# A change to a kernel

A Trainium2 kernel in raw Bass. Each change is traced through the code before it is run; then its result is given, and at the end why.

## The inputs

The reference program's inputs, by name, type and shape:

~~~text
x: float32 [1, 128, 256]
ctx_1024: float32 [1, 12544, 256]
mask_BxS2_bk1: bool [1, 12544]
mask_BxS2_ff1: float32 [1, 12544]
mask_BxSxS2_ik1: int32 [1, 128, 12544]
L0_xattn_w_kv: float32 [256, 2048]
L0_xattn_w_q: float32 [256, 1024]
L0_xattn_w_out1: float32 [1024, 256]
L0_xattn_w_out2: float32 [256, 256]
L0_xattn_gamma: float32 [256]
L0_attn_decay_logit: float32 []
L0_attn_out_scale: float32 []
L0_attn_q_scale: float32 [256]
L0_attn_k_scale: float32 [256]
L0_ffn_router_w: float32 [16, 256]
L0_ffn_router_bias: float32 [16]
L0_ffn_bank_mag: float32 [16, 256, 512]
L0_ffn_bank_freq: float32 [16, 256, 512]
L0_ffn_bank_phase: float32 [16, 512]
L0_ffn_bank_down: float32 [16, 512, 256]
L0_ffn_norm_w: float32 [256]
L1_xattn_Wq: float32 [256, 512]
L1_xattn_Wkv: float32 [256, 1024]
L1_xattn_Wo: float32 [512, 256]
L1_xattn_ln_x_g: float32 [256]
L1_xattn_ln_x_b: float32 [256]
L1_xattn_ln_l_g: float32 [256]
L1_xattn_ln_l_b: float32 [256]
L1_xattn_ln_o_g: float32 [256]
L1_xattn_ln_o_b: float32 [256]
L1_attn_ln_g: float32 [256]
L1_attn_ln_b: float32 [256]
L1_attn_mh_g: float32 [8, 64]
L1_attn_mh_b: float32 [8, 64]
L1_attn_W_up_l: float32 [512, 256]
L1_attn_b_up_l: float32 [512]
L1_attn_W_up_r: float32 [512, 256]
L1_attn_b_up_r: float32 [512]
L1_attn_W_down: float32 [256, 512]
L1_attn_b_down: float32 [256]
L1_attn_conv_w: float32 [4]
L1_attn_conv_b: float32 []
L1_attn_W_skip: float32 [512, 512]
L1_attn_b_skip: float32 [512]
L1_attn_W_i: float32 [8, 512]
L1_attn_b_i: float32 [8]
L1_attn_W_f: float32 [8, 512]
L1_attn_b_f: float32 [8]
L1_attn_W_o: float32 [512, 512]
L1_attn_b_o: float32 [512]
L1_attn_W_q: float32 [512, 512]
L1_attn_b_q: float32 [512]
L1_attn_W_k: float32 [512, 512]
L1_attn_b_k: float32 [512]
L1_attn_W_v: float32 [512, 512]
L1_attn_b_v: float32 [512]
L1_ffn_wr: float32 [256]
L1_ffn_br: float32 []
L1_ffn_W1: float32 [8, 256, 1024]
L1_ffn_b1: float32 [8, 1024]
L1_ffn_W2: float32 [8, 1024, 256]
L1_ffn_b2: float32 [8, 256]
L2_xattn_wq: float32 [256, 256]
L2_xattn_wk: float32 [256, 256]
L2_xattn_wv: float32 [256, 256]
L2_xattn_ln_gamma: float32 [256]
L2_xattn_ln_beta: float32 [256]
L2_xattn_dense_w: float32 [256, 256]
L2_xattn_dense_b: float32 [256]
L2_attn_W_qkv: float32 [256, 768]
L2_attn_W_o: float32 [256, 256]
L2_ffn_gate_w: float32 [8, 256]
L2_ffn_fc1_w: float32 [8, 1024, 256]
L2_ffn_fc1_b: float32 [8, 1, 1024]
L2_ffn_fc2_w: float32 [8, 1024, 256]
L2_ffn_fc2_b: float32 [8, 1, 256]
L3_attn_Wq: float32 [256, 256]
L3_attn_bq: float32 [256]
L3_attn_Wk: float32 [256, 256]
L3_attn_bk: float32 [256]
L3_attn_Wv: float32 [256, 256]
L3_attn_bv: float32 [256]
L3_attn_Wo: float32 [256, 256]
L3_attn_bo: float32 [256]
L3_ffn_g_info: float32 [12, 2, 256]
L3_ffn_W_qkv: float32 [256, 768]
L3_ffn_W_proj: float32 [256, 256]
L3_ffn_b_proj: float32 [256]
~~~

## The kernel

This version passes the check below. Parts that the changes do not touch are left out, as marked.

~~~python
from contextlib import ExitStack
import concourse.bass as bass
from concourse import mybir
ALU = mybir.AluOpType
ACT = mybir.ActivationFunctionType
AX = mybir.AxisListType
F32 = mybir.dt.float32
I32 = mybir.dt.int32
F32R = mybir.dt.float32r
T = 128
D = 256
DC = D // 128
S2 = 12544
CH = 896
CT = CH // 128
# ... lines 16 to 59 left out
    def sem(self, name):
        if name not in self.sems:
            self.sems[name] = self.nc.alloc_semaphore(f"{self.name}_{name}")
        return self.sems[name]
# ... lines 64 to 69 left out
def linker(eng, sem, base=0):
    count = [0]
    def link(ins):
        count[0] += 1
        ins.then_inc(sem, 1)
        eng.wait_ge(sem, base + count[0])
    link.count = count
    return link
def dve_moments(dve, link, src, st, mv, eps, done):
    link(dve.bn_stats(st, src))
    link(dve.bn_aggr(mv[:, 0:2], st))
    dve.tensor_scalar(mv[:, 1:2], mv[:, 1:2], eps, None, ALU.add).then_inc(done, 1)
def dve_rsqrt(dve, link, r, root, var):
    link(dve.reciprocal(r, root))
    link(dve.tensor_tensor(root, r, r, ALU.mult))
# ... lines 85 to 93 stand in the diff
        self.s, self.x, self.ident, self.ps = s, x, ident, ps
        self.st, self.mv = s.sb("x_st", [128, 6]), s.sb("x_mv", [128, 4])
        self.xn, self.xnT = s.sb("xn", [128, D]), s.sb("xnT", [128, DC, T])
# ... lines 97 to 104 stand in the diff
        s = self.s
        act.wait_ge(s.sem("x_var"), 1)
        act.activation(self.mv[:, 2:3], self.mv[:, 1:2], ACT.Sqrt).then_inc(s.sem("x_std"), 1)
    def pe(self, pe):
        s = self.s
        pe.wait_ge(s.sem("xn"), 1)
        for c in range(DC):
            mm = pe.transpose(self.ps[:, c * 128:(c + 1) * 128], self.xn[:, c * 128:(c + 1) * 128], self.ident[:, :])
        mm.then_inc(s.sem("xnT_ps"), 1)
def cols(ps, c=DC):
    return ps[:, 0:c * 128].rearrange("p (c t) -> p c t", c=c)
def finish(eng, ins, sem, n=1):
    ins.then_inc(sem, 1)
    eng.wait_ge(sem, n)
def pe_transposes(pe, ps, src, ident, n=DC):
    for c in range(n):
        mm = pe.transpose(ps[:, c * 128:(c + 1) * 128], src[:, c * 128:(c + 1) * 128], ident[:, :])
    return mm
def pe_dense(pe, out, lhsT, rhs, n=DC):
    for c in range(n):
        mm = pe.matmul(out, lhsT(c), rhs(c), start=(c == 0), stop=(c == n - 1))
# ... lines 126 to 132 stand in the diff
        self.keysT_dram, self.mask_dram, self.tail, self.parts_dram = keysT_dram, mask_dram, tail, parts_dram
        self.side, self.norm_dram = side, norm_dram
        self.P, self.E = H // 2, H * self.HD
        self.N = NCH + (1 if tail is not None else 0)
        self.M = self.P * self.N
        E, P = self.E, self.P
        self.raw = s.sb("raw", [128, DC, CH])
        self.ctx = [s.sb(f"ctx_{i}", [128, 2, DC, CH], F32R) for i in ("high", "low")]
        self.wk = [s.sb(f"wk_{i}", [128, DC, E], F32R) for i in ("high", "low")]
        self.wv = [s.sb(f"wv_{i}", [128, DC, E], F32R) for i in ("high", "low")]
        self.q = [s.sb(f"q_{i}", [128, P, T], F32R) for i in ("high", "low")]
        self.k = [s.sb(f"k_{i}", [128, 2, CH], F32R) for i in ("high", "low")]
        self.v = s.sb("v", [128, 2, CT, 512])
        self.wo = s.sb("wo", [128, P, D]) if side is None else side.late_weights(P)
# ... lines 147 to 150 left out
        self.wq_raw, self.wk_raw, self.wv_raw = (v[:, 0:DC * E].rearrange("p (c e) -> p c e", c=DC) for v in places)
# ... lines 152 to 166 left out
            self.tail_parts = [s.sb(f"tail_{i}", [128, DC, T], F32R) for i in ("high", "low")]
        self.ps_s = [s.ps(f"s{i}", 2) for i in range(2)]
# ... lines 169 to 172 left out
        for u in range(self.M // 4):
            n, e = divmod(u, P // 4)
            steps = range(4 * u - 2, 4 * u + 2) if u else range(2)
            mine = [(n, t, e) for t in range(self.tiles(n))]
# ... lines 177 to 194 left out
        self.before = {use: uses[i - 2] for i, use in enumerate(uses) if i >= 2}
# ... lines 196 to 211 left out
        return m < self.M and m % self.P == self.P - 1
    def wait(self, eng, name, count):
        if count > 0:
            eng.wait_ge(self.s.sem(name), count)
# ... lines 216 to 223 stand in the diff
        s = self.s
        for n in range(NCH):
            self.wait(sp, "c_low", 2 * n)
            if n > 0:
                self.sp_raw(sp, n)
            if n > 0 and self.norm_dram is not None:
                self.sp_norm(sp, n)
            if self.mask_dram is not None:
                self.wait(sp, "bias", n)
                sp.dma_start(self.raw_mask[:, :], self.mask_dram[n * CH:(n + 1) * CH].partition_broadcast(128)).then_inc(s.sem("mask_in"), 16)
            if self.parts_dram is not None and n > 0:
                self.sp_save(sp, n - 1)
            if self.side is not None and n != 1:
                self.side.sp_rows(sp, max(n - 1, 0))
            if self.side is None and n == 0:
# ... lines 239 to 245 left out
    def sp_raw(self, sp, n):
        sp.dma_start(self.raw[:, :, :], self.keysT_dram[:, :, n * CH:(n + 1) * CH]).then_inc(self.s.sem("raw_in"), 16)
    def sp_norm(self, sp, n):
        for name, dst, src in (("mean", self.mean, self.norm_dram[0]), ("rstd", self.rstd, self.norm_dram[1])):
            sp.dma_start(dst[:, :], src[n * CH:(n + 1) * CH].partition_broadcast(128)).then_inc(self.s.sem(name + "_in"), 16)
    def sp_out(self, sp):
        sp.dma_start(self.wo[:, :, :], self.A[self.prefix + "wo"]).then_inc(self.s.sem("wo_in"), 16)
# ... lines 253 to 258 left out
    def pe_queries(self, pe, nxT, nxT_sem):
# ... lines 260 to 262 left out
        for g in range(self.P // 4):
# ... lines 264 to 266 left out
            mm.then_inc(s.sem("q_ps"), 1)
    def pe_slot(self, pe, *use):
        if use in self.before:
            kind, i, half = self.before[use]
            if kind == "k":
                pe.wait_ge(self.s.sem("k_low"), self.k_count(i, half))
# ... lines 273 to 275 left out
                pe.wait_ge(self.s.sem("side"), i + 1)
            elif kind == "sum":
                pe.wait_ge(self.s.sem("summed"), i + 1)
            else:
                pe.wait_ge(self.s.sem(f"p{kind}{half}"), i + 1)
        return self.ps_kv[self.slot[use]]
    def pe_keys(self, pe, m, i):
        s = self.s
        n, pr = divmod(m, self.P)
# ... lines 285 to 290 left out
        high, low = self.parts(n)
# ... lines 292 to 296 left out
    def pe_group(self, pe, use):
        s = self.s
        if use[0] == "v":
            n, t, e = self.groups[use[1]]
            weights, done = [w[:, :, e * 512:(e + 1) * 512] for w in self.wv], s.sem("v_ps")
        else:
            n, t = divmod(use[1], CT)
            weights, done = [w[:, :, :] for w in self.side.w], s.sem("side_ps")
# ... lines 305 to 309 left out
        high, low = self.parts(n)
# ... lines 311 to 314 left out
        mm.then_inc(done, 1)
    def pe_scores(self, pe, m):
        s = self.s
        n, pr = divmod(m, self.P)
        pe.wait_ge(s.sem("k_low"), self.k_all(m))
        pe.wait_ge(s.sem("q_lows"), self.P // 4)
        for a in range(2):
            self.wait(pe, f"max{a}", m)
        for i, (lo, width) in enumerate(self.halves(n)):
            for j, (q, k) in enumerate(((0, 0), (1, 0), (0, 1))):
                for a in range(2):
                    half = slice(64 * a, 64 * a + 64)
# ... lines 327 to 356 left out
    def pe_values(self, pe, m):
        s = self.s
        n, pr = divmod(m, self.P)
# ... lines 360 to 374 left out
    def pe(self, pe):
        s = self.s
        pe.wait_ge(s.sem("w_low"), 1)
        for i in range(2):
            self.pe_keys(pe, 0, i)
        for m in range(self.M + 2):
# ... lines 381 to 391 left out
            if m == 0:
                pe.wait_ge(s.sem("w_low"), 2 if self.side is None else 3)
# ... lines 394 to 397 left out
    def act_context(self, act, n):
# ... lines 399 to 405 left out
        for c in range(DC):
            if self.norm_dram is not None:
                act.wait_ge(s.sem(f"normed{c}"), n + 1)
            act.activation(self.ctx[0][:, n % 2, c, :], self.raw[:, c, :], ACT.Copy).then_inc(s.sem("c_high"), 1)
    def act_keys(self, act, m, i):
# ... lines 411 to 413 left out
        act.activation(self.k[0][:, m % 2, lo:lo + width], self.ps_kv[self.slot["k", m, i]][:, 0:width],
                       ACT.Copy).then_inc(s.sem("k_high"), 1)
    def act_group(self, act, use):
# ... lines 417 to 426 left out
        act.activation(self.v[:, u % 2, t, :], ps[:, :], ACT.Copy).then_inc(s.sem("v"), 1)
    def act_exp(self, act, m, a):
        s = self.s
        n, pr = divmod(m, self.P)
# ... lines 431 to 435 left out
        self.wait(act, "l", m - self.RING + 1)
        act.activation(self.p[:, (2 * m + a) % 4, 0:width], self.sm[:, a, 0:width], ACT.Exp, scale=-1.0,
                       bias=self.negm[:, n % 2, 2 * pr + a:2 * pr + a + 1],
                       accum_out=self.rs[:, m % self.RING, a:a + 1]).then_inc(s.sem(f"p{a}"), 1)
    def act_turned(self, act, m, a):
# ... lines 441 to 445 left out
        act.activation(self.pT[:, i % 4, 0:tiles, :], cols(self.turned_banks(m, a)[0], tiles),
                       ACT.Copy).then_inc(s.sem(f"pta{a}"), 1)
    def act_alpha(self, act, m):
        s = self.s
# ... lines 450 to 472 stand in the diff
            if m < self.M:
                self.act_exp(act, m, 0)
            if 0 < m <= self.M:
# ... lines 476 to 486 left out
    def dve_prepare(self, dve):
        s = self.s
        dve.memset(self.acc[:, :, :], 0.0).then_inc(s.sem("cleared"), 1)
        dve.memset(self.l[:, :], 0.0).then_inc(s.sem("cleared"), 1)
        dve.memset(self.far[:, :], -FAR).then_inc(s.sem("cleared"), 1)
# ... lines 492 to 508 stand in the diff
        dve.wait_ge(s.sem("k_high"), self.k_count(m, i))
        dve.tensor_tensor(self.k[1][:, m % 2, lo:lo + width], self.ps_kv[self.slot["k", m, i]][:, 0:width],
                          self.k[0][:, m % 2, lo:lo + width].bitcast(F32), ALU.subtract).then_inc(s.sem("k_low"), 1)
    def dve_max(self, dve, m, a):
        s = self.s
        n, pr = divmod(m, self.P)
        h, parts, width = 2 * pr + a, len(self.halves(n)), self.halves(n)[0][1]
# ... lines 516 to 519 left out
        if self.mask_dram is not None:
            dve.wait_ge(s.sem("bias"), n + 1)
        bias = self.bias[:, n % 2 if self.mask_dram is not None else 0, 0:parts * width]
# ... lines 523 to 526 left out
    def dve_diff(self, dve, m):
        s = self.s
        n, pr = divmod(m, self.P)
# ... lines 530 to 532 left out
        self.wait(dve, "alpha", m - self.RING + 1)
        old = self.negm[:, 1 - n % 2, hs] if n > 0 else self.far[:, :].to_broadcast([128, 2])
        dve.tensor_tensor(self.diff[:, m % self.RING, :], self.negm[:, n % 2, hs], old, ALU.subtract).then_inc(s.sem("diff"), 1)
    def dve_turned(self, dve, m, a):
        s = self.s
        i, n = 2 * m + a, m // self.P
        if self.tiles(n) > 4:
# ... lines 540 to 543 left out
            dve.tensor_copy(self.pT[:, i % 4, 4:CT, :], cols(self.turned_banks(m, a)[1], CT - 4)).then_inc(s.sem(f"ptb{a}"), 1)
# ... lines 545 to 549 left out
    def dve_acc(self, dve, m):
        s = self.s
        pr = m % self.P
# ... lines 553 to 555 left out
        for a in range(2):
            mine = self.acc[:, 2 * pr + a, :]
            dve.scalar_tensor_tensor(out=mine, in0=mine, scalar=self.alpha[:, m % self.RING, a:a + 1],
                                     in1=self.ps_o[:, 64 * a:64 * a + 64],
                                     op0=ALU.mult, op1=ALU.add).then_inc(s.sem("acc"), 1)
    def dve(self, dve):
# ... lines 562 to 567 stand in the diff
                self.side.dve_summed(dve, n, self.ps_kv[self.slot["sum", n, 0]])
            for i in range(self.parts_of(m + 1)):
                self.dve_keys(dve, m + 1, i)
            if m < self.M:
# ... lines 572 to 588 left out
        dve.reciprocal(self.l[:, :], self.l[:, :]).then_inc(s.sem("inverse"), 1)
        dve.wait_ge(s.sem("inverse"), 1)
        dve.tensor_tensor(self.acc[:, :, :], self.acc[:, :, :], add_cols(self.l[:, :], self.HD), ALU.mult).then_inc(s.sem("attended"), 1)
    def norm_part(self, eng, n, c):
# ... lines 593 to 598 left out
        eng.tensor_tensor(part, part, self.mean[:, :], ALU.subtract).then_inc(s.sem(f"centered{c}"), 1)
# ... lines 600 to 606 left out
    def pool_context(self, pool, n):
        s = self.s
        for c in range(DC):
            pool.wait_ge(s.sem("c_high"), 2 * n + c + 1)
            pool.tensor_tensor(self.ctx[1][:, n % 2, c, :], self.raw[:, c, :], self.ctx[0][:, n % 2, c, :].bitcast(F32),
                               ALU.subtract).then_inc(s.sem("c_low"), 1)
    def pool_bias(self, pool, n):
# ... lines 614 to 616 left out
        if n < NCH:
            pool.wait_ge(s.sem("mask_in"), (n + 1) * 16)
            pool.tensor_scalar(self.bias[:, n % 2, :], self.raw_mask[:, :], 1.0, -FAR, ALU.subtract, ALU.mult).then_inc(s.sem("bias"), 1)
        else:
            pool.memset(self.bias[:, n % 2, 0:T], 0.0).then_inc(s.sem("bias"), 1)
    def pool(self, pool):
        s = self.s
        if self.norm_dram is not None:
            self.norm_part(pool, 0, 0)
        self.pool_context(pool, 0)
        if self.mask_dram is not None:
            self.pool_bias(pool, 0)
        if self.norm_dram is not None:
            self.pool_norm(pool, 1)
        if self.tail is not None:
            pool.wait_ge(s.sem("tail_high"), 1)
            pool.tensor_tensor(self.tail_parts[1][:, :, :], self.tail, self.tail_parts[0][:, :, :].bitcast(F32),
                               ALU.subtract).then_inc(s.sem("tail_low"), 1)
        if self.side is not None:
            self.side.pool_start(pool)
        pool.wait_ge(s.sem("cleared"), 3)
# ... lines 638 to 643 stand in the diff
                pool.wait_ge(s.sem(f"p{a}"), m + 1)
            pool.wait_ge(s.sem("l_scaled"), m + 1)
            pool.tensor_tensor(self.l[:, hs], self.l[:, hs], self.rs[:, r, :], ALU.add).then_inc(s.sem("l"), 1)
            if pr == 0:
                if n + 1 < NCH:
                    self.pool_context(pool, n + 1)
                if n + 1 < self.N and self.mask_dram is not None:
# ... lines 651 to 658 stand in the diff
        pe.wait_ge(s.sem("attended"), 1)
        for pr in range(P):
            mm = pe.transpose(self.ps_s[pr // 4][:, 0, (pr % 4) * T:(pr % 4 + 1) * T],
                              self.acc[:, 2 * pr:2 * pr + 2, :].rearrange("p h e -> p (h e)"), self.ident[:, :])
            if pr % 4 == 3:
# ... lines 664 to 666 left out
        for pr in range(P):
            mm = pe.matmul(ps[:, 0:D], flat[:, pr, :], self.wo[:, pr, :], start=(pr == 0), stop=(pr == P - 1))
        mm.then_inc(s.sem("out_ps"), 1)
    def dve_outputs(self, dve):
        s, P = self.s, self.P
        flat = self.pT[:, :, :, :].rearrange("p b t k -> p (b t) k")
        for g in range(P // 4):
            dve.wait_ge(s.sem("attT_ps"), g + 1)
            dve.tensor_copy(flat[:, 4 * g:4 * g + 4, :], cols(self.ps_s[g][:, 0, :], 4)).then_inc(s.sem("attT"), 1)
class ContextSide:
    W = 258
    def __init__(self, s, A):
        self.s, self.A = s, A
        self.w = [s.sb(f"side_{i}", [128, DC, 512], F32R) for i in ("high", "low")]
        self.rows = s.sb("rows", [128, CT, D])
        self.kv = s.sb("side_kv", [128, CT, 2 * self.W])
        self.g, self.b = s.sb("side_g", [128, D]), s.sb("side_b", [128, D])
        self.masks = s.sb("side_masks", [128, NCH * CT, 2])
        self.st, self.mv = s.sb("side_st", [128, CT, 2, 6]), s.sb("side_mv", [128, CT, 2, 2])
        self.var, self.half, self.r = (s.sb("side_" + n, [128, CT, 2]) for n in ("var", "half", "r"))
        self.scale, self.shift = s.sb("side_scale", [128, CT, 2]), s.sb("side_shift", [128, CT, 2])
# ... lines 688 to 691 left out
    def wait(self, eng, name, count):
        if count > 0:
            eng.wait_ge(self.s.sem(name), count)
# ... lines 695 to 702 left out
    def sp_small(self, sp):
        s, A = self.s, self.A
        for dst, src in ((self.g, "L2_xattn_ln_gamma"), (self.b, "L2_xattn_ln_beta")):
            sp.dma_start(dst[:, :], A[src].partition_broadcast(128)).then_inc(s.sem("side_gb_in"), 16)
        sp.dma_start(self.beta[:, 0:NCH * CT], A["mask_ff1"]).then_inc(s.sem("side_mask_in"), 16)
    def act_in(self, act, i, ps):
# ... lines 709 to 712 left out
        act.activation(self.kv[:, t, :].rearrange("p (b e) -> p b e", b=2)[:, :, 0:D],
                       ps[:, :].rearrange("p (b e) -> p b e", b=2), ACT.Copy).then_inc(s.sem("side"), 1)
# ... lines 715 to 717 left out
    def dve_step(self, dve, n, pr):
        if pr > 0:
            self.dve_means(dve, n, range(2 * pr - 2, min(2 * pr, CT)))
        if pr < 4:
            for t in range(2 * pr, min(2 * pr + 2, CT)):
# ... lines 723 to 728 stand in the diff
        s = self.s
        dve.wait_ge(s.sem("side"), n * CT + t + 1)
        self.wait(dve, "side_mv", n * 2 * CT)
        dve.bn_stats(self.st[:, t, 0, :], self.k(t)).then_inc(s.sem("side_st"), 1)
        dve.bn_stats(self.st[:, t, 1, :], self.v(t)).then_inc(s.sem("side_st"), 1)
    def dve_means(self, dve, n, tiles):
        s = self.s
        for t in tiles:
            dve.wait_ge(s.sem("side_st"), 2 * (CT * n + t + 1))
            self.wait(dve, "side_v", n)
            for i in range(2):
                dve.bn_aggr(self.mv[:, t, i, :], self.st[:, t, i, :]).then_inc(s.sem("side_mv"), 1)
# ... lines 741 to 750 left out
        for _ in range(3):
# ... lines 752 to 754 left out
    def dve_scales(self, dve, n):
# ... lines 756 to 758 left out
        link = linker(dve, s.sem("side_steps"), 14 * n)
        link(dve.tensor_scalar(self.var[:, :, :], self.mv[:, :, :, 1], 1e-6, None, ALU.add))
        self.dve_inverse_root(dve, link, self.r[:, :, :], self.half[:, :, :], self.var[:, :, :])
        mine = slice(n * CT, (n + 1) * CT)
# ... lines 763 to 771 left out
    def dve_rows_end(self, dve):
# ... lines 773 to 775 left out
        link = linker(dve, s.sem("row_steps"))
        mean, var, half, r = (self.row_part(i) for i in range(4))
# ... lines 778 to 788 left out
    def dve_end(self, dve, link):
        s, kv = self.s, self.A["kv_sum"]
# ... lines 791 to 806 left out
    def pool_step(self, pool, n, pr):
        s = self.s
        if pr == 4:
            self.wait(pool, "sum_ps", n)
            for at in (D, self.W + D):
                pool.tensor_copy(self.kv[:, :, at:at + 2], self.masks[:, n * CT:(n + 1) * CT, :]).then_inc(s.sem("side_masks"), 1)
            pool.wait_ge(s.sem("side_scale"), n + 1)
            for t in range(CT):
                ins = pool.tensor_scalar(self.k(t), self.k(t), self.scale[:, t, 0:1], self.shift[:, t, 0:1], ALU.mult, ALU.add)
            ins.then_inc(s.sem("side_z"), 1)
            for t in range(CT):
                ins = pool.tensor_scalar(self.v(t), self.v(t), self.scale[:, t, 1:2], self.shift[:, t, 1:2], ALU.mult, ALU.add)
            ins.then_inc(s.sem("side_v"), 1)
            k = self.kv[:, :, 0:D]
            gain, shift = (v[:, :].unsqueeze(1).to_broadcast([128, CT, D]) for v in (self.g, self.b))
            pool.wait_ge(s.sem("side_z"), n + 1)
# ... lines 823 to 830 stand in the diff
        pe.wait_ge(s.sem("side_masks"), 2 * n + 2)
        pe.wait_ge(s.sem("side_k"), n + 1)
        for c in range(DC):
            for t in range(CT):
                mm = pe.matmul(ps[:, c * 130:(c + 1) * 130], self.kv[:, t, c * 128:(c + 1) * 128],
                               self.kv[:, t, D + c * 130:D + (c + 1) * 130], start=(t == 0), stop=(t == CT - 1))
        mm.then_inc(s.sem("sum_ps"), 1)
    def pe_stats(self, pe, ps, ident):
        s, NT = self.s, NCH * CT
        pe.wait_ge(s.sem("side_stats"), 1)
        for i, part in enumerate((0, 3)):
            mm = pe.transpose(ps[0:NT, i * 128:(i + 1) * 128], self.row_part(part), ident[:, :])
        mm.then_inc(s.sem("stats_ps"), 1)
    def act_stats(self, act, ps):
        s, NT = self.s, NCH * CT
        act.wait_ge(s.sem("stats_ps"), 1)
        act.activation(self.rows[0:NT, 2:3, :], ps[0:NT, 0:D].rearrange("p (a e) -> p a e", a=1), ACT.Copy).then_inc(s.sem("stats"), 1)
        act.wait_ge(s.sem("stats"), 1)
        for i, name in enumerate(("ctx_mean", "ctx_rstd")):
            act.dma_start(self.A[name].rearrange("(t k) -> t k", k=128), self.rows[0:NT, 2, i * 128:(i + 1) * 128]).then_inc(s.sem("stats_out"), 16)
class RowNorm:
    def __init__(self, s, name, eps):
        self.s, self.name, self.eps = s, name, eps
        self.st, self.mv = s.sb(name + "_st", [128, 6]), s.sb(name + "_mv", [128, 4])
# ... lines 855 to 862 stand in the diff
def load_rows(sp, s, A, rows):
    for name, dst, src in rows:
        sp.dma_start(dst[:, :], A[src].partition_broadcast(128)).then_inc(s.sem(name + "_in"), 16)
def stage_l0_xattn(nc, A, x, ident):
    H = 16
    with Stage(nc, "l0x", fast=2 * (2 * DC * CH + 2 * DC * H * 64 + H // 2 * T + 2 * CH + DC * 512)) as s:
        side = ContextSide(s, A)
        pa = ProjectedAttention(s, H, A, "L0_xattn_", ident, 0.125, A["ctxT"], parts_dram=(A["ctx_high"], A["ctx_low"]), side=side)
        wo2, gam = pa.raw[:, 0, 0:2 * D].rearrange("p (c e) -> p c e", c=DC), pa.raw[:, 1, 0:D]
        h1, y = pa.sm[:, 0, 0:D], pa.sm[:, 0, D:2 * D]
        h1T = pa.sm[:, 1, 0:D].rearrange("p (c t) -> p c t", c=DC)
        ps_a, ps_b = pa.ps_kv
        nx, ny = NormX(s, x, ident, ps_a), RowNorm(s, "y", 1e-5)
# ... lines 876 to 883 stand in the diff
            sp.dma_start(wo2, A["L0_xattn_w_out2"]).then_inc(s.sem("wo2_in"), 16)
            load_rows(sp, s, A, [("gamma", gam, "L0_xattn_gamma")])
            for j in range(2):
                sp.wait_ge(s.sem(f"saved{j}"), NCH // 2 * 32)
        @block.tensor
        def _(pe):
            nx.pe(pe)
            pa.pe_queries(pe, nx.xnT, s.sem("xnT"))
            pa.pe(pe)
            side.pe_stats(pe, pa.ps_ta, ident)
            pa.pe_outputs(pe, ps_a)
# ... lines 895 to 910 left out
        def _(dve):
# ... lines 912 to 921 left out
            dve.tensor_copy(h1T, cols(ps_b)).then_inc(s.sem("h1T"), 1)
# ... lines 923 to 927 left out
def stage_l1_xattn(nc, A, x, ident):
    H = 8
    with Stage(nc, "l1x", fast=2 * (2 * DC * CH + 2 * DC * H * 64 + H // 2 * T + 2 * CH + DC * T)) as s:
        lat, latT = s.sb("lat", [128, D]), s.sb("latT", [128, DC, T])
        pa = ProjectedAttention(s, H, A, "L1_xattn_", ident, 1.0 / 64, A["ctxT"], mask_dram=A["mask_bk1"], tail=latT[:, :, :],
                                norm_dram=(A["ctx_mean"], A["ctx_rstd"]))
        lg, lb, og, ob = (s.sb(n, [128, D]) for n in ("lg", "lb", "og", "ob"))
        y = s.sb("y", [128, D])
        ps_a = pa.ps_kv[0]
        n0, n1, ny = RowNorm(s, "n0", 1e-5), RowNorm(s, "n1", 1e-5), RowNorm(s, "y", 1e-5)
# ... lines 938 to 949 stand in the diff
        def _(pe):
            pe.wait_ge(s.sem("lat"), 1)
            pe_transposes(pe, ps_a, lat, ident).then_inc(s.sem("latT_ps"), 1)
            pa.pe_queries(pe, latT, s.sem("latT"))
            pa.pe(pe)
            pa.pe_outputs(pe, ps_a)
        @block.scalar
        def _(act):
# ... lines 958 to 960 left out
            act.activation(pa.tail_parts[0][:, :, :], latT[:, :, :], ACT.Copy).then_inc(s.sem("tail_high"), 1)
            pa.act(act)
# ... lines 963 to 967 left out
        def _(dve):
# ... lines 969 to 974 left out
            finish(dve, dve.tensor_tensor(lat[:, :], lat[:, :], lb[:, :], ALU.add), s.sem("lat"))
            dve.wait_ge(s.sem("latT_ps"), 1)
            dve.tensor_copy(latT[:, :, :], cols(ps_a)).then_inc(s.sem("latT"), 1)
# ... lines 978 to 988 left out
def stage_l2_xattn(nc, A, x, ident):
    with Stage(nc, "l2x") as s:
        wq, wd = s.sb("wq", [128, DC, D]), s.sb("wd", [128, DC, D])
# ... lines 992 to 998 left out
        hm, kv = A["head_mask"], A["kv_sum"]
        block = s.block()
        @block.sync
        def _(sp):
            sp.dma_start(wq[:, :, :], A["L2_xattn_wq"]).then_inc(s.sem("wq_in"), 16)
# ... lines 1004 to 1011 left out
        def _(pe):
# ... lines 1013 to 1015 left out
            pe_dense(pe, ps_b[:, 0:D], lambda c: nx.xnT[:, c, :], lambda c: wq[:, c, :]).then_inc(s.sem("q_ps"), 1)
# ... lines 1017 to 1034 left out
        def _(dve):
# ... lines 1036 to 1040 left out
            dve.tensor_tensor(kvd[:, :, 128:136], hm[:, :].unsqueeze(1).to_broadcast([128, DC, 8]),
                              kv[:, :, 128:129].to_broadcast([128, DC, 8]), ALU.mult).then_inc(s.sem("kvd"), 1)
            dve.wait_ge(s.sem("q_ps"), 1)
            nq.dve(dve, link, q[:, :], ps_b[:, 0:D])
            for name in ("g", "b", "bd"):
                dve.wait_ge(s.sem(name + "_in"), 16)
# ... lines 1047 to 1050 left out
            dve.tensor_copy(qT[:, :, :], cols(ps_a)).then_inc(s.sem("qT"), 1)
# ... lines 1052 to 1060 left out
            dve.tensor_copy(attT[:, :, :], cols(ps_a)).then_inc(s.sem("attT"), 1)
# ... lines 1062 to 1067 left out
def stage_l3_xattn(nc, A, x, ident):
    H, P, G, SEG, NS = 16, 8, 49, 14, 7
# ... lines 1070 to 1072 left out
    with Stage(nc, "l3x", fast=fast) as s:
# ... lines 1074 to 1076 left out
        st, mv, xn = s.sb("x_st", [128, 6]), s.sb("x_mv", [128, 4]), s.sb("xn", [128, D])
        wide = s.sb("wide", [128, P, 2, 16, 4])
        raw = s.sb("raw", [128, 2, CH], I32)
# ... lines 1080 to 1085 left out
        ps_s = [s.ps(f"s{i}", 2) for i in range(2)]
# ... lines 1087 to 1089 left out
        def wait(eng, name, count):
            if count > 0:
                eng.wait_ge(s.sem(name), count)
# ... lines 1093 to 1105 left out
        before = {use: uses[i - 3] for i, use in enumerate(uses) if i >= 3}
# ... lines 1107 to 1138 left out
        def _(pe):
            pe.wait_ge(s.sem("wide"), 1)
            for g in range(P):
                mm = pe.transpose(ps_s[g // 4][:, 0, (g % 4) * T:(g % 4 + 1) * T],
                                  wide[:, g, :, :, :].rearrange("p a r b -> p (a r b)"), ident[:, :])
                if g % 4 == 3:
                    mm.then_inc(s.sem("q_ps"), 1)
# ... lines 1146 to 1211 left out
        def _(act):
            def mask(n):
                wait(act, "bias", n - 1)
                act.dma_start(raw[:, n % 2, :], A["mask_ik1"][:, n * CH:(n + 1) * CH]).then_inc(s.sem(f"raw_in{n % 2}"), 16)
            mask(0)
            mask(1)
            act.wait_ge(s.sem("x_var"), 1)
            act.activation(mv[:, 2:3], mv[:, 1:2], ACT.Sqrt).then_inc(s.sem("x_std"), 1)
            for i in range(2):
                act.wait_ge(s.sem("q_ps"), i + 1)
                for a in range(2):
                    half = slice(64 * a, 64 * a + 64)
                    act.activation(qs[half, 4 * i:4 * i + 4, a, :], cols(ps_s[i][half, 0, :], 4), ACT.Copy).then_inc(s.sem("qs"), 1)
            for i in range(2):
                act.activation(eye[:, i, :], ident[:, :], ACT.Copy).then_inc(s.sem("eye"), 1)
# ... lines 1227 to 1234 left out
        def _(pool):
# ... lines 1236 to 1238 left out
            for n in range(NCH):
                pool.wait_ge(s.sem(f"raw_in{n % 2}"), (n // 2 + 1) * 16)
                pool.tensor_scalar(bias[:, n * CH:(n + 1) * CH], raw[:, n % 2, :], NEG, -NEG, ALU.mult, ALU.add).then_inc(s.sem("bias"), 1)
            def largest(g):
# ... lines 1243 to 1247 left out
                pool.tensor_tensor(rest[:, 0, :], negm[:, 0, :], w[0], ALU.subtract).then_inc(s.sem("m_part"), 1)
# ... lines 1249 to 1251 left out
                pool.tensor_tensor(w[2], rest[:, 0, :], w[1], ALU.subtract).then_inc(s.sem("m"), 1)
# ... lines 1253 to 1266 left out
        def _(dve):
# ... lines 1268 to 1270 left out
                dve.memset(kst[:, 0, lo:lo + SEG * T].bitcast(F32), 1.0).then_inc(s.sem("ones0"), 1)
            link(dve.memset(far[:, :], -FAR))
            link(dve.memset(qs[:, :, :, :].bitcast(F32), 0.0))
# ... lines 1274 to 1281 stand in the diff
            split = "p (g a r) -> p g a r"
            for b, src in ((0, qh[:, :].bitcast(F32)), (1, qh[:, :].bitcast(F32)), (2, xn[:, :])):
                link(dve.tensor_copy(wide[:, :, :, :, b], src.rearrange(split, a=2, r=16)))
            dve.sem_inc(s.sem("wide"), 1)
            def largest(k):
# ... lines 1287 to 1294 left out
                dve.tensor_tensor_reduce(junk[:, a, :].rearrange("p (i c) -> p i c", i=2), ps_s[a][:, :, 0:HALF],
# ... lines 1296 to 1303 left out
            def turn(g):
                b = slot["turn", g]
                dve.wait_ge(s.sem("out_ps"), g + 1)
                parts = ps_t[b][:, 0:T].rearrange("p (h a e) -> p h a e", h=2, a=2)
                dve.tensor_copy(acc[:, 2 * g:2 * g + 2, :], parts[:, 0, :, :]).then_inc(s.sem("acc"), 1)
# ... lines 1309 to 1332 left out
def stage_l0_attn(nc, A, x, ident):
    with Stage(nc, "l0a") as s:
# ... lines 1335 to 1341 left out
        ps_a, ps_s, ps_y = s.ps("ps_a"), s.ps("ps_s"), s.ps("ps_y")
# ... lines 1343 to 1357 left out
        def _(pe):
            nx.pe(pe)
            pe.wait_ge(s.sem("kx"), 2 * DC)
            pe_dense(pe, ps_s[:, 0:T], lambda c: kx[:, c, :], lambda c: qx[:, c, :]).then_inc(s.sem("s_ps"), 1)
            pe.wait_ge(s.sem("sw"), 1)
            pe.matmul(ps_y[:, 0:D], sw[:, :], nx.xn[:, :], start=True, stop=True).then_inc(s.sem("y_ps"), 1)
        @block.scalar
        def _(act):
            nx.act(act)
            act.wait_ge(s.sem("dl_in"), 16)
            act.activation(dk[:, 0:1], dl[:, :], ACT.Tanh, scale=0.5).then_inc(s.sem("tanh"), 1)
        @block.vector
        def _(dve):
# ... lines 1371 to 1378 left out
            for k in range(BITS):
                link(dve.tensor_scalar(bit[:, :], steps[:, :], k, 1, ALU.logical_shift_right, ALU.bitwise_and))
                dst = w if k == 0 else fac
# ... lines 1382 to 1396 left out
            dve.tensor_tensor(sw[:, :], ps_s[:, 0:T], w[:, :], ALU.mult).then_inc(s.sem("sw"), 1)
# ... lines 1398 to 1401 left out
class SmallHeads:
    H, HD = 16, 16
    def __init__(self, s, A, x, ident, w, bias=None, q_scale=1.0):
        self.s, self.A, self.ident, self.w_dram, self.bias_dram, self.q_scale = s, A, ident, w, bias, q_scale
# ... lines 1406 to 1444 left out
    def dve_heads(self, dve):
        s, hm = self.s, self.A["head_mask"]
        dve.wait_ge(s.sem("qkT_ps"), 1)
        finish(dve, dve.tensor_copy(self.qkT[:, :, :], cols(self.ps_a, 4)), s.sem("qkT"))
# ... lines 1449 to 1453 left out
class OutProjection:
    def __init__(self, s, A, x, ident, w, ps_t, ps_o, bias=None):
        self.s, self.A, self.x, self.ident, self.w_dram, self.bias_dram = s, A, x, ident, w, bias
# ... lines 1457 to 1471 left out
    def dve(self, dve, link):
        s, x = self.s, self.x
        dve.wait_ge(s.sem("yT_ps"), 1)
        dve.tensor_copy(self.yT[:, :, :], cols(self.ps_t)).then_inc(s.sem("yT"), 1)
# ... lines 1476 to 1480 left out
def stage_l2_attn(nc, A, x, ident):
    with Stage(nc, "l2a") as s:
        hd = SmallHeads(s, A, x, ident, "L2_attn_W_qkv")
        op = OutProjection(s, A, x, ident, "L2_attn_W_o", hd.ps_a, hd.ps_b)
        mu, var, std = s.sb("mu", [128, 16]), s.sb("var", [128, 16]), s.sb("std", [128, 16])
# ... lines 1486 to 1503 left out
        def _(act):
            hd.nx.act(act)
            act.wait_ge(s.sem("k_var"), 1)
            act.activation(std[:, :], var[:, :], ACT.Sqrt).then_inc(s.sem("k_std"), 1)
        @block.vector
        def _(dve):
# ... lines 1510 to 1518 left out
            dve.tensor_scalar(var[:, :], var[:, :], 1 / 16, 1e-5, ALU.mult, ALU.add).then_inc(s.sem("k_var"), 1)
# ... lines 1520 to 1530 left out
class SmallSoftmax:
# ... lines 1532 to 1534 left out
    def dve(self, dve, link, src, bias=None):
        s = self.s
        for g in range(4):
            dst, gs = self.p[:, 4 * g:4 * g + 4, :], slice(4 * g, 4 * g + 4)
# ... lines 1539 to 1543 left out
            dve.tensor_tensor(dst, a, add_cols(self.m[:, gs], T), ALU.subtract).then_inc(s.sem(self.name + "_shifted"), 1)
    def act(self, act):
        s = self.s
        for g in range(4):
            act.wait_ge(s.sem(self.name + "_shifted"), g + 1)
            dst = self.p[:, 4 * g:4 * g + 4, :]
            act.activation(dst, dst, ACT.Exp).then_inc(s.sem(self.name + "_exp"), 1)
# ... lines 1551 to 1555 left out
class SmallValues:
# ... lines 1557 to 1559 left out
    def pe(self, pe, ready, count):
        s, hd = self.s, self.hd
        for g in range(4):
            pe.wait_ge(ready, count(g))
# ... lines 1564 to 1571 left out
    def act(self, act):
        for g in range(4):
            act.wait_ge(self.s.sem("pT_ps"), g + 1)
            act.activation(self.pT[:, 4 * g:4 * g + 4, :], cols(self.hd.ps_h[g], 4), ACT.Copy).then_inc(self.s.sem("pT"), 1)
# ... lines 1576 to 1718 left out
    link(dve.scalar_tensor_tensor(out=onehot, in0=onehot, scalar=-1000.0, in1=iota, op0=ALU.mult, op1=ALU.add))
# ... lines 1720 to 1725 left out
        self.s, self.A, self.x, self.ident, self.prefix = s, A, x, ident, prefix
# ... lines 1727 to 1734 left out
        s, A, p = self.s, self.A, self.prefix
# ... lines 1736 to 1738 left out
        s, A, p = self.s, self.A, self.prefix
# ... lines 1740 to 1842 left out
def stage_l2_ffn(nc, A, x, ident):
    E = 8
    CAP = 2 * -(-T // E)
    with Stage(nc, "l2f") as s:
# ... lines 1847 to 1875 left out
        def _(dve):
# ... lines 1877 to 1880 left out
            dve.tensor_scalar(sc[:, :], ps_k[:, 0:E], r[:, 1:2], None, ALU.subtract).then_inc(s.sem("shifted"), 1)
# ... lines 1882 to 1898 left out
def stage_l0_ffn(nc, A, x, ident):
# ... lines 1900 to 1906 left out
    with Stage(nc, "l0f") as s:
# ... lines 1908 to 1914 left out
        sp_, pos, mag = (s.sb(n, [128, 2, 2, F]) for n in ("sp", "pos", "mag"))
# ... lines 1916 to 1923 left out
        def wait(eng, name, count):
            if not isinstance(count, int) or count > 0:
                eng.wait_ge(s.sem(name), count)
# ... lines 1927 to 1937 left out
        def _(sp):
            def load(j, e):
                for name, dst in (("freq", wf), ("mag", wm)):
                    sp.dma_start(dst[:, j, :, :], A["L0_ffn_bank_" + name][bass.ds(e, 1), :, :, :]).then_inc(s.sem(f"{name}_in{j}"), 16)
# ... lines 1942 to 1995 left out
        def _(act):
# ... lines 1997 to 1999 left out
            def step(n, k):
# ... lines 2001 to 2010 left out
                if exists(n):
# ... lines 2012 to 2014 left out
                    for j in range(2):
                        wait(act, "hT_ps", n * 2 + 1 + j)
                        wait(act, "expert_ps", n * 2)
                        act.activation(hT[:, j, :, :], cols(ps_t[j], FC), ACT.Copy).then_inc(s.sem("hT"), 1)
# ... lines 2019 to 2022 left out
        def _(dve):
# ... lines 2024 to 2031 left out
            dve.tensor_tensor(r[:, 0:1], m[:, 1:2], m[:, 0:1], ALU.subtract).then_inc(s.sem("second"), 1)
# ... lines 2033 to 2107 left out
def stage_l1_attn(nc, A, x, ident):
    H, HD, I = 8, 64, 512
# ... lines 2110 to 2113 left out
    with Stage(nc, "mls") as s:
# ... lines 2115 to 2138 left out
        P = [s.ps(f"P{n}") for n in range(8)]
# ... lines 2140 to 2142 left out
        def _(sp):
# ... lines 2144 to 2146 left out
            for n in ("skip", "v", "o", "q", "k"):
                sp.dma_start(wts[n][:, :, :], A[PFX + "W_" + n]).then_inc(s.sem(f"w_{n}_in"), 16)
# ... lines 2149 to 2172 left out
        def _(pe):
# ... lines 2174 to 2201 left out
            for n, ps in (("q", P[0]), ("k", P[1])):
                pe.wait_ge(s.sem(f"w_{n}_in"), 16)
# ... lines 2204 to 2244 left out
        def _(act):
# ... lines 2246 to 2254 left out
            act.activation(em[:, :], mx[:, :], ACT.Exp, scale=-1.0).then_inc(s.sem("em"), 1)
            for g in range(2):
                act.wait_ge(s.sem("dm"), 4 * g + 4)
                act.activation(dm[:, 4 * g:4 * g + 4, :], dm[:, 4 * g:4 * g + 4, :], ACT.Exp,
                               scale=-1.0).then_inc(s.sem("decay_all"), 1)
# ... lines 2260 to 2262 left out
        def _(dve):
# ... lines 2264 to 2279 left out
            dve.tensor_copy(xaT[:, :, :], cols(P[0])).then_inc(s.sem("xaT"), 1)
# ... lines 2281 to 2295 left out
            dve.tensor_copy(xtT[:, :, :], cols(P[3], IC)).then_inc(s.sem("xtT"), 1)
# ... lines 2297 to 2319 left out
            dve.wait_ge(s.sem("q_ps"), 1)
# ... lines 2321 to 2475 left out
def program(nc, A, stages):
    with ExitStack() as ctx:
        x = ctx.enter_context(nc.sbuf_tensor("x", [T, D], F32))
        ident = ctx.enter_context(nc.sbuf_tensor("ident", [128, 128], F32))
        A["head_mask"] = ctx.enter_context(nc.sbuf_tensor("head_mask", [128, 8], F32))
# ... lines 2481 to 2483 left out
        A["kv_sum"] = ctx.enter_context(nc.sbuf_tensor("kv_sum", [128, DC, 129], F32))
        A["att_order"] = nc.dram_tensor("att_order", (16, T, 16), F32, kind="Internal").ap()
        A["ctx_high"] = nc.dram_tensor("ctx_high", (D, S2), F32, kind="Internal").ap()
        A["ctx_low"] = nc.dram_tensor("ctx_low", (D, S2), F32, kind="Internal").ap()
# ... lines 2488 to 2515 left out
    arrays, A = {}, {}
    for name, a in layouts(inputs).items():
        arrays[f"in_{name}"] = a
        A[name] = nc.dram_tensor(f"in_{name}", a.shape, mybir.dt.from_np(a.dtype), kind="ExternalInput").ap()
# ... lines 2520 to 2523 left out
~~~

## The check

Each version is built for the chip and then run in the instruction-level simulator with its race detector on. The run must end, and the outputs must be finite and agree with the reference within bounds. A version can fail by a data race, a semaphore race, a deadlock, NaN or inf, wrong values, a read of memory that it has not written, or a refusal by the build. The simulator fills memory that was never written with NaN and refuses most reads of bytes that still belong to an earlier tile. The race detector takes semaphore waits and drains, with what follows from them, as order. Queue order serves between TensorE's matmuls and transposes, except in the row-tile case below; on another engine it does not order a compute instruction's write after an earlier compute instruction's read, whatever the distance. It also counts as data races, when nothing orders them, two engines on one PSUM bank and 32-partition quadrant, reads included; two matmuls from different row tiles of one tiling mode into one bank and quadrant; and two Pool instructions in which different Q7 cores both read or both write the same 16 partitions, the cores being counted from each operand's start partition. A wait on an engine's compute instruction covers its earlier compute instructions. Most reads of SBUF or PSUM bytes last written under another tensor's name are refused, padding included.

## Change 1, to the kernel above

~~~diff
--- before.py
+++ after.py
@@ -85,9 +85,14 @@
     link(dve.tensor_tensor(root, root, var, ALU.mult))
     link(dve.tensor_scalar(root, root, -0.5, 1.5, ALU.mult, ALU.add))
     link(dve.tensor_tensor(r, r, root, ALU.mult))
-def dve_rescale(dve, link, dst, src, mv, done):
-    dve_rsqrt(dve, link, mv[:, 3:4], mv[:, 2:3], mv[:, 1:2])
-    dve.tensor_scalar(dst, src, mv[:, 0:1], mv[:, 3:4], ALU.subtract, ALU.mult).then_inc(done, 1)
+def dve_rescale(dve, link, dst, src, mv, std, done):
+    half, r = mv[:, 3:4], mv[:, 2:3]
+    link(dve.tensor_scalar(half, mv[:, 1:2], -0.5, None, ALU.mult))
+    dve.wait_ge(std, 1)
+    link(dve.reciprocal(r, r))
+    link(dve.tensor_scalar(half, half, r, r, ALU.mult, ALU.mult))
+    link(dve.scalar_tensor_tensor(out=r, in0=half, scalar=1.5, in1=r, op0=ALU.add, op1=ALU.mult))
+    dve.tensor_scalar(dst, src, mv[:, 0:1], r, ALU.subtract, ALU.mult).then_inc(done, 1)
     dve.wait_ge(done, 1)
 class NormX:
     def __init__(self, s, x, ident, ps):
@@ -97,8 +102,7 @@
     def dve(self, dve, link):
         s = self.s
         dve_moments(dve, link, self.x[:, :], self.st[:, :], self.mv, 1e-5, s.sem("x_var"))
-        dve.wait_ge(s.sem("x_std"), 1)
-        dve_rescale(dve, link, self.xn[:, :], self.x[:, :], self.mv, s.sem("xn"))
+        dve_rescale(dve, link, self.xn[:, :], self.x[:, :], self.mv, s.sem("x_std"), s.sem("xn"))
         dve.wait_ge(s.sem("xnT_ps"), 1)
         dve.tensor_copy(self.xnT[:, :, :], self.ps[:, 0:D].rearrange("p (c t) -> p c t", c=DC)).then_inc(s.sem("xnT"), 1)
     def act(self, act):
@@ -126,7 +130,7 @@
     return mm
 class ProjectedAttention:
     HD = 64
-    RING = 4
+    RING = 8
     def __init__(self, s, H, A, prefix, ident, scale, keysT_dram, mask_dram=None, tail=None, parts_dram=None, side=None,
                  norm_dram=None):
         self.s, self.H, self.A, self.prefix, self.ident, self.scale = s, H, A, prefix, ident, scale
@@ -216,8 +220,10 @@
     def parts(self, n):
         return [c[:, n % 2, :, :] for c in self.ctx] if n < NCH else [c[:, :, :] for c in self.tail_parts]
     def sp_weights(self, sp):
-        for name, dst in (("wk", self.wk_raw), ("wq", self.wq_raw), ("wv", self.wv_raw)):
+        for name, dst in (("wq", self.wq_raw), ("wk", self.wk_raw)):
             sp.dma_start(dst, self.A[self.prefix + name]).then_inc(self.s.sem(name + "_in"), 16)
+    def sp_late_weights(self, sp):
+        sp.dma_start(self.wv_raw, self.A[self.prefix + "wv"]).then_inc(self.s.sem("wv_in"), 16)
         if self.side is not None:
             sp.dma_start(self.side_raw, self.A["L2_xattn_wkv"]).then_inc(self.s.sem("side_in"), 16)
     def sp(self, sp):
@@ -450,23 +456,27 @@
         act.wait_ge(s.sem("diff"), m + 1)
         self.wait(act, "acc", 2 * (m - self.RING) + 2)
         act.activation(self.alpha[:, m % self.RING, :], self.diff[:, m % self.RING, :], ACT.Exp).then_inc(s.sem("alpha"), 1)
-    def act_prepare(self, act):
-        s = self.s
-        weights = [("wk", self.wk, self.wk_raw), ("wv", self.wv, self.wv_raw)]
-        if self.side is not None:
-            weights.append(("side", self.side.w, self.side_raw))
-        for i, (name, (high, _), raw) in enumerate(weights):
-            act.wait_ge(s.sem(name + "_in"), 16)
-            act.activation(high[:, :, :], raw, ACT.Copy).then_inc(s.sem("w_high"), 1)
-            for g in range(self.P // 4 if i == 0 else 0):
-                act.wait_ge(s.sem("q_ps"), g + 1)
-                act.activation(self.q[0][:, 4 * g:4 * g + 4, :], cols(self.ps_s[g][:, 0, :], 4), ACT.Copy,
-                               scale=self.scale).then_inc(s.sem("q_high"), 1)
+    def act_weights(self, act, name):
+        s = self.s
+        (high, _), raw = {"wk": (self.wk, self.wk_raw), "wv": (self.wv, self.wv_raw),
+                          "side": (self.side.w, self.side_raw) if self.side is not None else (None, None)}[name]
+        act.wait_ge(s.sem(name + "_in"), 16)
+        act.activation(high[:, :, :], raw, ACT.Copy).then_inc(s.sem("w_high"), 1)
+    def act_queries(self, act):
+        s = self.s
+        for g in range(self.P // 4):
+            act.wait_ge(s.sem("q_ps"), g + 1)
+            act.activation(self.q[0][:, 4 * g:4 * g + 4, :], cols(self.ps_s[g][:, 0, :], 4), ACT.Copy,
+                           scale=self.scale).then_inc(s.sem("q_high"), 1)
     def act(self, act):
+        self.act_weights(act, "wk")
         self.act_context(act, 0)
-        self.act_prepare(act)
+        self.act_queries(act)
         for i in range(2):
             self.act_keys(act, 0, i)
+        self.act_weights(act, "wv")
+        if self.side is not None:
+            self.act_weights(act, "side")
         for m in range(self.M + 2):
             for i in range(self.parts_of(m + 1)):
                 self.act_keys(act, m + 1, i)
@@ -492,17 +502,16 @@
         if self.mask_dram is None:
             dve.memset(self.bias[:, :, :], 0.0).then_inc(s.sem("cleared"), 1)
         dve.wait_ge(s.sem("cleared"), 4 if self.mask_dram is None else 3)
-        weights = [(self.wk, self.wk_raw), (self.wv, self.wv_raw)]
-        if self.side is not None:
-            weights.append((self.side.w, self.side_raw))
-        for i, ((high, low), raw) in enumerate(weights):
-            dve.wait_ge(s.sem("w_high"), i + 1)
-            dve.tensor_tensor(low[:, :, :], raw, high[:, :, :].bitcast(F32), ALU.subtract).then_inc(s.sem("w_low"), 1)
-            for g in range(self.P // 4 if i == 0 else 0):
-                dve.wait_ge(s.sem("q_high"), g + 1)
-                mine = slice(4 * g, 4 * g + 4)
-                dve.scalar_tensor_tensor(out=self.q[1][:, mine, :], in0=cols(self.ps_s[g][:, 0, :], 4), scalar=self.scale,
-                                         in1=self.q[0][:, mine, :].bitcast(F32), op0=ALU.mult, op1=ALU.subtract).then_inc(s.sem("q_lows"), 1)
+        self.dve_weights(dve, self.wk, self.wk_raw, 1)
+        for g in range(self.P // 4):
+            dve.wait_ge(s.sem("q_high"), g + 1)
+            mine = slice(4 * g, 4 * g + 4)
+            dve.scalar_tensor_tensor(out=self.q[1][:, mine, :], in0=cols(self.ps_s[g][:, 0, :], 4), scalar=self.scale,
+                                     in1=self.q[0][:, mine, :].bitcast(F32), op0=ALU.mult, op1=ALU.subtract).then_inc(s.sem("q_lows"), 1)
+    def dve_weights(self, dve, parts, raw, count):
+        s = self.s
+        dve.wait_ge(s.sem("w_high"), count)
+        dve.tensor_tensor(parts[1][:, :, :], raw, parts[0][:, :, :].bitcast(F32), ALU.subtract).then_inc(s.sem("w_low"), 1)
     def dve_keys(self, dve, m, i):
         s = self.s
         lo, width = self.halves(m // self.P)[i]
@@ -562,6 +571,9 @@
         s = self.s
         for i in range(2):
             self.dve_keys(dve, 0, i)
+        self.dve_weights(dve, self.wv, self.wv_raw, 2)
+        if self.side is not None:
+            self.dve_weights(dve, self.side.w, self.side_raw, 3)
         for m in range(self.M + 2):
             if self.side is not None and m > 0 and self.closes(m - 1):
                 n = (m - 1) // self.P
@@ -638,6 +650,8 @@
         for m in range(self.M):
             n, pr = divmod(m, self.P)
             hs, r = slice(2 * pr, 2 * pr + 2), m % self.RING
+            if self.side is not None:
+                self.side.pool_step(pool, n, pr)
             pool.wait_ge(s.sem("alpha"), m + 1)
             pool.tensor_tensor(self.l[:, hs], self.l[:, hs], self.alpha[:, r, :], ALU.mult).then_inc(s.sem("l_scaled"), 1)
             for a in range(2):
@@ -651,8 +665,6 @@
                     self.pool_bias(pool, n + 1)
             if pr == 1 and self.norm_dram is not None and n + 2 < NCH:
                 self.pool_norm(pool, n + 2)
-            if self.side is not None:
-                self.side.pool_step(pool, n, pr)
     def pe_outputs(self, pe, ps):
         s, P = self.s, self.P
         flat = self.pT[:, :, :, :].rearrange("p b t k -> p (b t) k")
@@ -723,6 +735,9 @@
                 self.dve_moments(dve, n, t)
         if pr == 4:
             self.dve_scales(dve, n)
+        if pr == 6:
+            dve.wait_ge(self.s.sem("side_shifted"), n + 1)
+            dve.tensor_scalar(self.kv[:, :, 0:D], self.kv[:, :, 0:D], 0.0, 1e-6, ALU.max, ALU.add).then_inc(self.s.sem("side_k"), 1)
         if pr > 0:
             self.dve_row(dve, n, pr - 1)
     def dve_moments(self, dve, n, t):
@@ -823,8 +838,6 @@
             pool.tensor_tensor(k, k, gain, ALU.mult).then_inc(s.sem("side_gained"), 1)
             pool.wait_ge(s.sem("side_gained"), n + 1)
             pool.tensor_tensor(k, k, shift, ALU.add).then_inc(s.sem("side_shifted"), 1)
-            pool.wait_ge(s.sem("side_shifted"), n + 1)
-            pool.tensor_scalar(k, k, 0.0, 1e-6, ALU.max, ALU.add).then_inc(s.sem("side_k"), 1)
     def pe_sum(self, pe, n, ps):
         s = self.s
         pe.wait_ge(s.sem("side_v"), n + 1)
@@ -855,8 +868,7 @@
     def dve(self, dve, link, dst, src):
         s = self.s
         dve_moments(dve, link, src, self.st[:, :], self.mv, self.eps, s.sem(self.name + "_var"))
-        dve.wait_ge(s.sem(self.name + "_std"), 1)
-        dve_rescale(dve, link, dst, src, self.mv, s.sem(self.name))
+        dve_rescale(dve, link, dst, src, self.mv, s.sem(self.name + "_std"), s.sem(self.name))
     def act(self, act):
         act.wait_ge(self.s.sem(self.name + "_var"), 1)
         act.activation(self.mv[:, 2:3], self.mv[:, 1:2], ACT.Sqrt).then_inc(self.s.sem(self.name + "_std"), 1)
@@ -876,8 +888,9 @@
         block = s.block()
         @block.sync
         def _(sp):
+            pa.sp_weights(sp)
             pa.sp_raw(sp, 0)
-            pa.sp_weights(sp)
+            pa.sp_late_weights(sp)
             side.sp_small(sp)
             pa.sp(sp)
             sp.wait_ge(s.sem("c_low"), 2 * NCH)
@@ -938,12 +951,13 @@
         block = s.block()
         @block.sync
         def _(sp):
+            load_rows(sp, s, A, [("lg", lg, "L1_xattn_ln_l_g"), ("lb", lb, "L1_xattn_ln_l_b")])
             for i, n in enumerate("gb"):
                 sp.dma_start(pa.gain[:, i, :], A[f"L1_xattn_x_{n}_cols"]).then_inc(s.sem("gain_in"), 16)
             pa.sp_raw(sp, 0)
             pa.sp_norm(sp, 0)
-            load_rows(sp, s, A, [("lg", lg, "L1_xattn_ln_l_g"), ("lb", lb, "L1_xattn_ln_l_b")])
             pa.sp_weights(sp)
+            pa.sp_late_weights(sp)
             pa.sp(sp)
             load_rows(sp, s, A, [("og", og, "L1_xattn_ln_o_g"), ("ob", ob, "L1_xattn_ln_o_b")])
         @block.tensor
@@ -1274,8 +1288,7 @@
             link(dve.memset(wide[:, :, :, :, :], 0.0))
             link(dve.memset(qb[:, :, :, :].bitcast(F32), 0.0))
             dve_moments(dve, link, x[:, :], st[:, :], mv, 1e-5, s.sem("x_var"))
-            dve.wait_ge(s.sem("x_std"), 1)
-            dve_rescale(dve, link, xn[:, :], x[:, :], mv, s.sem("xn"))
+            dve_rescale(dve, link, xn[:, :], x[:, :], mv, s.sem("x_std"), s.sem("xn"))
             link(dve.tensor_scalar(xn[:, :], xn[:, :], 0.25, None, ALU.mult))
             link(dve.tensor_copy(qh[:, :], xn[:, :]))
             link(dve.tensor_tensor(xn[:, :], xn[:, :], qh[:, :].bitcast(F32), ALU.subtract))
~~~

### Trace

1. The hunks, in order.
- `dve_rescale`: `mv[:, 3:4]` becomes `half`, `mv[:, 2:3]` becomes `r`; the wait on `std` moves inside, after a new `tensor_scalar` that reads `mv[:, 1:2]`.
- `NormX.dve`: its own wait on `x_std` goes; the semaphore is passed instead.
- `RING` 4 to 8: indices of `alpha`, `rs`, `diff`.
- `sp_weights` is split: `wq`, `wk` first, then `sp_late_weights` with `wv` and side.
- `act_prepare` is split into `act_weights` and `act_queries`; semaphores `w_high`, `q_high`.
- `dve_prepare` and the new `dve_weights`; semaphores `w_low`, `q_lows`.
- DVE main: late weights after `dve_keys(0, i)`.
- Pool loop: `side.pool_step` moves from the end to the start of a trip.
- `ContextSide.dve_step`: at `pr == 6` DVE clamps `kv` and signals `side_k`; the Pool clamp goes.
- `RowNorm.dve` and stage l3x: the same removal of the `_std` wait.
- DMA issue order in l0x and l1x.

2. Arithmetic of `dve_rescale`. With v = var + eps and root = sqrt(v), `half` = -0.5v, `r` = 1/root, `half` = -0.5v·r·r, `r` = (half + 1.5)·r. That is the same Newton step as `dve_rsqrt`, r(1.5 - 0.5·v·r²). The two pointer scalars `r, r` share a dtype, fp32. All operands of the Newton step are SBUF columns. Values are right provided each read sees its producer.

3. Ordering inside the new `dve_rescale`. The instruction just before it is the last line of `dve_moments`: `dve.tensor_scalar(mv[:, 1:2], mv[:, 1:2], eps, None, ALU.add).then_inc(done, 1)`. It is not wrapped in `link`, and `dve_moments` has no wait on `done`. The next DVE instruction is `link(dve.tensor_scalar(half, mv[:, 1:2], -0.5, None, ALU.mult))`. `link` issues the instruction first and then does `ins.then_inc(sem, 1)` and `eng.wait_ge(sem, base + count[0])`, so its wait follows the read. What orders this read of `mv[:, 1:2]` after the write?

4. Test with counts, first use with a fresh link. `bn_stats` raises the link semaphore to 1, wait 1; `bn_aggr` raises it to 2, wait 2; the eps add raises `x_var` to 1 and DVE waits on nothing; the `-0.5` multiply reads `mv[:, 1:2]`, raises the link to 3, wait 3. The wait at 2 covers only `bn_aggr` and earlier. `dve.wait_ge(std, 1)` is the next wait that would imply `x_var` >= 1, through ACT's `act.wait_ge(s.sem("x_var"), 1)`, and it stands after the read. In the old text `dve.wait_ge(s.sem("x_std"), 1)` stood before everything in `dve_rescale`, and that chain DVE eps add, ACT Sqrt, DVE ordered it. The removed wait is therefore the line that carried this order.

5. Could DVE queue order serve? The Trainium skill's VectorE page says the DRAIN does not make a same-engine read-after-write safe: with no semaphore between two consecutive DVE ops, stale reads are measured. The check's text gives queue order to TensorE only and takes waits and drains as order. No explicit drain instruction stands between the two. So an unordered write and read of the same four bytes per partition exists, on every schedule.

6. Other callers. `RowNorm.dve` calls `dve_moments` then `dve_rescale` with no line between, and l3x prints the same adjacency. `NormX.dve` likewise. The pattern is in every stage that normalises, including the l0x stage.

7. ACT's concurrent access. ACT reads `mv[:, 1:2]` and writes `mv[:, 2:3]`; DVE meanwhile reads `mv[:, 1:2]` and writes `mv[:, 3:4]`. Two reads and disjoint columns: no fault. DVE touches `mv[:, 2:3]` only after `std`.

8. Weight counts. ACT is the only producer of `w_high`: wk gives 1, wv 2, side 3. DVE waits 1, 2, 3 and gives `w_low` 1, 2, 3. PE begins with `w_low` >= 1 and at m == 0 needs 2 or 3. Is there a cycle? PE does keys (0, 0) and (0, 1) before m == 0, ACT then DVE convert those, and the late weights after them need DMA, ACT and then DVE. DVE's `dve_keys(0, i)` needs `k_high`, made by ACT before `act_weights("wv")`. No cycle. The placement of the raw weights is in left-out lines and cannot be tested further.

9. `RING` 8. `m % 8` indexes buffers whose declarations are left out; waits use `m - self.RING`, so at m = 7 nothing is waited and at m = 8 `acc` >= 2 is asked, which is step 0's pair. Consistent with eight slots.

10. Pool step moved. At `pr == 4` of chunk 0 Pool waits `side_scale` >= 1 before `l` of m = 4. DVE raises it in `dve_step(n, 4)`. Can DVE be held first by Pool's `l`? The printed dependence on `l` is ACT's `self.wait(act, "l", m - self.RING + 1)`, which at m = 8 asks 1, long met. At m = 4 nothing is asked, and even at m = 11 it asks 4, equal to the four finished trips 0 to 3. The larger ring gives this slack; no cycle shows.

11. `side_k` on DVE. It waits `side_shifted` >= n + 1, raised by Pool's last add at `pr == 4`; a wait on an engine's compute instruction covers its earlier compute instructions. `kv` columns 0:D are written in SBUF with immediates, legal for VectorE. `pe_sum` waits `side_k` >= n + 1 and runs at chunk close. Next chunk's ACT write into `kv` sits behind lines left out; the PE read follows the DVE write, so a wait on `sum_ps` would cover both.

12. SP order. Each transfer keeps its own semaphore, `wq_in`, `wk_in`, `wv_in`, `side_in`; reordering creates no shared count. The l1x rows `lg`, `lb` move earlier with unchanged waits.

13. Weighing. Steps 8 to 12 leave no demonstrated fault. Steps 3 to 5 give an unordered DVE read of `mv[:, 1:2]` after the unwaited eps add, present at the first normalisation and independent of timing. The forecast is a data race on that column.

Verdict before the run: it fails with a data race (chance of passing: 4 in 100).

### Result

The version failed with a data race.

~~~text
RaceCondition: Single-core race (core 0)
READ(l0x_sbuf) without proper synchronization with prior op WRITE(l0x_sbuf) which is DVE instruction #3, but this READ is only synchronized with DVE instructions through #2.
Prior Instruction I-17482 : DVE TensorScalarPtr wait:S[l0x_dve_steps]>=2 out=[dt.float32@l0x_sbuf_set+27090:[[28160, 128], [1, 1]]] in=[dt.float32@l0x_sbuf_set+27090:[[28160, 128], [1, 1]], 0.00001] op0=AluOpType.add reverse0=False op1=AluOpType.bypass reverse1=False apply_transpose=False is_tensor_scalar_addr=False is_scalar_tensor_tensor=False is_tensor_tensor_scan=False negate_second_output=False  update:S[l0x_x_var]++1
Current Instruction I-17483 : DVE TensorScalarPtr out=[dt.float32@l0x_sbuf_set+27092:[[28160, 128], [1, 1]]] in=[dt.float32@l0x_sbuf_set+27090:[[28160, 128], [1, 1]], -0.5] op0=AluOpType.mult reverse0=False op1=AluOpType.bypass reverse1=False apply_transpose=False is_tensor_scalar_addr=False is_scalar_tensor_tensor=False is_tensor_tensor_scan=False negate_second_output=False  update:S[l0x_dve_steps]++1
~~~

## Trying a fix

Steps 3 to 5 found it: DVE instruction #3, I-17482, is the eps add on column 27090, and I-17483 is the -0.5 multiply that reads it, synchronized only through #2. A wait on `done` in `dve_moments` serves all three printed callers and keeps the early multiply.

~~~diff
--- before.py
+++ after.py
@@ -80,4 +80,5 @@
     link(dve.bn_aggr(mv[:, 0:2], st))
     dve.tensor_scalar(mv[:, 1:2], mv[:, 1:2], eps, None, ALU.add).then_inc(done, 1)
+    dve.wait_ge(done, 1)
 def dve_rsqrt(dve, link, r, root, var):
     link(dve.reciprocal(r, root))
~~~

The add raises `done` to 1 before DVE waits for it, so the multiply is ordered and no cycle arises; ACT's wait on the same count stays valid. Each printed caller passes its own semaphore, used once. Link counts and space are unchanged. The remaining risk is a second fault behind this one, above all over the left-out places of `wv_raw` and `side_raw`, now read later, or the larger `RING`. Chance of passing: 77 in 100.

The patched version passed the check.

The run confirms that one wait on `done` in `dve_moments` cures the fault for the three printed callers; the patched version was not run on a chip. The wait is the order needed and no more. The -0.5 multiply can still overlap ACT's Sqrt, and no part of the change is given up. The feared second fault did not show in the simulator, but no run tested the other hunks alone.

## Why change 1 failed

The rule that decides the case is the check's: waits and drains give order, and queue order, which serves between TensorE's matmuls and transposes except in the row-tile case, does not serve between DVE compute instructions, so a DVE read needs a wait or a drain that covers the earlier DVE write.

In the kernel before the change, the unlinked add was protected by the wait on `x_std`, or on the `_std` semaphore of a `RowNorm`, before `dve_rescale`, because ACT's Sqrt waits for the variance first.

The Trainium skill's VectorE page agrees for the chip: the failing version is exposed there to a stale variance.

The trace in hindsight. The forecast was right, decided by steps 3 to 5. Step 4 is false where it says "`dve.wait_ge(std, 1)` is the next wait that would imply `x_var` >= 1": the wait at link count 3 comes earlier and, as a wait on an engine's compute instruction covers its earlier compute instructions, already covers the eps add. It still follows the read, so the finding stands.

Steps 8, 9 and 11 met left-out lines: the raw weight placement, the ring buffers' declarations and the lines around ACT's write into `kv`. The patched version leaves those hunks alone and passes, which settles these doubts and the Pool ordering of step 10 for the simulator only.

To carry over. When a semaphore wait is moved down past a newly inserted instruction, check whether that wait was also the only order, directly or through another engine, between an earlier access and a conflicting access of the inserted instruction. On VectorE this holds even when the earlier access is the engine's own previous instruction.
